# A change to a kernel

A Trainium2 kernel in raw Bass. Each change is traced through the code before it is run; then its result is given, and at the end why.

## The inputs

From the reference program:

~~~python
kernel_name = 'mk_prb_d2_jaxref_r8_bd7df1'
~~~

The reference program's inputs, by name, type and shape:

~~~text
L0_attn_x: float32 [8, 256, 128]
L0_attn_Wq: float32 [128, 128]
L0_attn_bq: float32 [128]
L0_attn_Wk: float32 [128, 128]
L0_attn_bk: float32 [128]
L0_attn_Wv: float32 [128, 128]
L0_attn_bv: float32 [128]
L0_attn_Wo: float32 [128, 128]
L0_attn_bo: float32 [128]
L0_ffn_Wr: float32 [128, 8]
L0_ffn_W1: float32 [8, 128, 512]
L0_ffn_b1: float32 [8, 512]
L0_ffn_W2: float32 [8, 512, 128]
L0_ffn_b2: float32 [8, 128]
L1_attn_Wq: float32 [128, 128]
L1_attn_bq: float32 [128]
L1_attn_Wk: float32 [128, 32]
L1_attn_bk: float32 [32]
L1_attn_Wv: float32 [128, 32]
L1_attn_bv: float32 [32]
L1_attn_Wo: float32 [128, 128]
L1_attn_bo: float32 [128]
L1_ffn_ln_scale: float32 [128]
L1_ffn_ln_bias: float32 [128]
L1_ffn_router_w: float32 [8, 128]
L1_ffn_router_b: float32 [8]
L1_ffn_up_w: float32 [8, 512, 128]
L1_ffn_up_b: float32 [8, 512]
L1_ffn_down_w: float32 [8, 128, 512]
L1_ffn_down_b: float32 [8, 128]
~~~

## The kernel

This version passes the check below. Parts that the changes do not touch are left out, as marked.

~~~python
from contextlib import ExitStack
import numpy as np
import concourse.bass as bass
from concourse import mybir
F32 = mybir.dt.float32
F32R = mybir.dt.float32r
BF16 = mybir.dt.bfloat16
U32 = mybir.dt.uint32
ALU = mybir.AluOpType
ACT = mybir.ActivationFunctionType
AX = mybir.AxisListType
P = 128
NB, T, C = 8, 256, 128
NT = NB * T // P
TPB = T // P
NH, HD = 16, 8
NKV = 4
E0, H0 = 8, 512
CAP = int(T / E0 * 1.25)
NSLOT = E0 * CAP
GCH = [(0, 3), (3, 3), (6, 2)]
E1, H1 = 8, 512
# ... lines 23 to 26 left out
NROW = NTILE * P
GRP = 4
NGRP = (NTILE + GRP - 1) // GRP
SCALE = float(HD) ** -0.5
# ... lines 31 to 38 stand in the diff
CO_I8 = 4 * P + 2 * T
CO_IN = CO_I8 + E0
CO_SEL = CO_IN + CAP
CO_THR = CO_SEL + 4
# ... lines 43 to 49 stand in the diff
CO_LN = CO_RW + E1
CO_UB = CO_LN + 2
NCONST = CO_UB + 2 * (KS + 16) + KS + 4 + 4 + HC
def constants(w):
# ... lines 54 to 62 left out
    for row in range(P):
        i = row % HD
        a, b = (cos, sin) if i < HD // 2 else (sin, cos)
        t[row, CO_C:CO_C + T] = a[i % (HD // 2)]
        t[row, CO_S:CO_S + T] = b[i % (HD // 2)]
# ... lines 68 to 77 stand in the diff
    for a in range(2):
        t[:, CO_BQ + 2 + a] = halves(w["L1_attn_bq"], a)
        t[0:NKV * HD, CO_BQ + 4 + a] = halves(w["L1_attn_bk"], a)
    t[:, CO_B1:CO_B1 + E0 * HC] = w["L0_ffn_b1"].reshape(E0 * HC, P).T
# ... lines 82 to 90 left out
def layer_weights(w):
    q1, k1 = w["L1_attn_Wq"], w["L1_attn_Wk"]
    return [np.concatenate([w["L0_attn_Wq"], w["L0_attn_Wk"], w["L0_attn_Wv"], w["L0_attn_Wo"], w["L0_ffn_Wr"]], axis=1),
            np.concatenate([halves(q1, 0), halves(q1, 1), halves(k1, 0), halves(k1, 1), w["L1_attn_Wv"], w["L1_attn_Wo"]],
# ... lines 95 to 100 stand in the diff
    for t in range(2 * NB + 3):
        a, b, c, d = (divmod(x, NB) if 0 <= x < 2 * NB else None for x in (t, t - 1, t - 2, t - 3))
        g, e = (x if 0 <= x < NB else None for x in (t - 3, t - 4))
        def add(kind, batch, *rest):
            if batch is not None:
                plan.append((kind, *batch, *rest))
        def ffn0(kind, batch, *rest):
            if batch is not None:
                plan.append((kind, 0, batch, *rest))
        def layer1(kind, batch):
# ... lines 111 to 120 stand in the diff
            if t == 1 and u == 0:
                plan += [("cum",), ("keys",)]
            if t == 3 and u == 0:
                plan.append(("rcon",))
# ... lines 125 to 153 stand in the diff
                plan.append(("r1" + "cd"[u],))
            if t == NB + 4 and u == 4:
                plan.append(("rank",))
            if t == NB + 4 and u == 5:
                plan.append(("slots",))
            if t == NB + 4 and u in (5, 8, 11):
                plan += [("scat", i) for i in range(2 * (u // 3 - 1), 2 * (u // 3 - 1) + 2)]
            if t == NB + 5 and u % 3 == 2:
                plan += [("scat", i) for i in range((6, 9, 11, 14, 16)[u // 3], (6, 9, 11, 14, 16)[u // 3 + 1])]
            if NB + 6 <= t < NB + 9 and u % 3 == 2:
                k = 4 * (t - NB - 6) + u // 3
                plan += [("back", i) for i in range(NT * k // 12, NT * (k + 1) // 12)]
            if t == NB + 8 and u in (6, 8):
                plan.append(("yc", u // 2 - 3))
            if t == NB + 9 and u in (0, 2, 4, 6, 7, 9):
                plan.append(("yc", {0: 2, 2: 3, 4: 4, 6: 5, 7: 6, 9: 7}[u]))
            if u == 4:
# ... lines 171 to 200 stand in the diff
            plan.append(("moe",))
    return plan
def nat_unit(v):
    return (0, range(2 * v, 2 * v + 2)) if v < 2 else (1, range(v - 2, v - 1))
UP_BANKS, TURN_BANKS, DOWN_BANKS = ("N0", "N1", "S0"), ("M0", "S1"), ("P0", "M1")
FFN_BANKS = "N0 N1 S0 S1 M0 M1".split()
# ... lines 207 to 256 left out
def build(nc, w, table, wp_d, moe_d, out):
    ctx = ExitStack()
    with ctx:
        def sb(name, shape, dt=F32):
            return ctx.enter_context(nc.sbuf_tensor(name, shape, dt))
        def sem(name):
            return ctx.enter_context(nc.semaphore(name))
        def dram(name, shape):
            return nc.dram_tensor(name, shape, F32, kind="Internal").ap()
        X = sb("X", [P, NT, C])
        XN = sb("XN", [P, NT, C])
        XT = sb("XT", [P, NT * P])
        K = sb("consts", [P, NCONST])
        ident, ones = K[:, CO_ID:CO_ID + P], K[:, CO_ONE:CO_ONE + P]
        cosr, sinr = K[:, CO_C:CO_C + T], K[:, CO_S:CO_S + T]
        identb, maskb, trib, oneb = (sb(n, [P, P], BF16) for n in ("identb", "maskb", "trib", "oneb"))
# ... lines 273 to 282 left out
        b1T, b2T = K[:, CO_B1:CO_B1 + E0 * HC], K[:, CO_B2:CO_B2 + E0]
        upb = K[:, CO_UB:NCONST]
        ucol = [sb(f"ucol{i}", [P, HC]) for i in range(2)]
        d2row = sb("d2row", [E1, C])
        rw, lns, lnb = K[:, CO_RW:CO_RW + E1], K[:, CO_LN:CO_LN + 1], K[:, CO_LN + 1:CO_LN + 2]
# ... lines 288 to 295 left out
        stats2, mv2 = sb("stats2", [P, NT, 6]), sb("mv2", [P, NT, 2])
        rstd2 = sb("rstd2", [P, NT])
        XQ = sb("XQ", [P, 4, T], F32R)
        ROT = [sb(f"ROT{i}", [P, 4, T]) for i in range(2)]
# ... lines 300 to 307 stand in the diff
        rcp = sb("rcp", [P, TPB, NH])
        ON = sb("ON", [P, TPB, C])
        ONT = sb("ONT", [P, T])
# ... lines 311 to 331 left out
        DM = late(6656, TPB * NSLOT).rearrange("p (q e n) -> p q e n", q=TPB, e=E0)
        GM = late(7296, TPB * NSLOT).rearrange("p (q e n) -> p q e n", q=TPB, e=E0)
# ... lines 334 to 346 left out
        E_XT = [late(7168 + P * i, P) for i in range(2)]
        gT = [LATE[0:E1, 7424 + 512 * i:7424 + 512 * (i + 1)] for i in range(2)]
        names = "N0 N1 S0 S1 P0 P1 M0 M1".split()
# ... lines 350 to 356 stand in the diff
        va_ok, zero_ok, ones_ok = sem("va_ok"), sem("zero_ok"), sem("ones_ok")
        mv_ok, rstd_ok, xn_ok, xt_ok = sem("mv_ok"), sem("rstd_ok"), sem("xn_ok"), sem("xt_ok")
        xbo_ok = sem("xbo_ok")
        dstep = sem("dstep")
        pstep = sem("pstep")
        vpea_ok, vpeb_ok = sem("vpea_ok"), sem("vpeb_ok")
        sel_ok, exin_ok, ex_ok, key_ok, gate_ok, lg_ok, xt0_ok = (
            sem(n) for n in ("sel_ok", "exin_ok", "ex_ok", "key_ok", "gate_ok", "lg_ok", "xt0_ok"))
        qhi_ok, qlo_ok, rot_ok, rsub_ok = sem("qhi_ok"), sem("qlo_ok"), sem("rot_ok"), sem("rsub_ok")
        scr_w = sem("scr_w")
# ... lines 367 to 374 stand in the diff
        x1_ok = sem("x1_ok")
        fw_in = [sem(f"fw_in{i}") for i in range(2)]
        up_full, up_free, h_ok, y_full, y_ok = (sem(n) for n in ("up_full", "up_free", "h_ok", "y_full", "y_ok"))
        ys_ok, x2_ok, mvb_ok, rstdb_ok, xnb_ok, ybo_ok = (sem(n) for n in ("ys_ok", "x2_ok", "mvb_ok", "rstdb_ok", "xnb_ok", "ybo_ok"))
        lg1_ok = sem("lg1_ok")
        mvc_ok, rstdc_ok, rc_ok, rcin_ok = sem("mvc_ok"), sem("rstdc_ok"), sem("rc_ok"), sem("rcin_ok")
        g1_ok = sem("g1_ok")
        xs_zero, ew_in = sem("xs_zero"), sem("ew_in")
        selx_ok, slot_ok, home_ok, cum_ok = sem("selx_ok"), sem("slot_ok"), sem("home_ok"), sem("cum_ok")
        scat_w = sem("scat_w")
        xs_in, ys_w = ([sem(f"{n}{i}") for i in range(2)] for n in ("xs_in", "ys_w"))
        back_in = [sem(f"back_in{i}") for i in range(4)]
        et_full, et_ok, ew1_ok, ew2_ok, eu_full, eh_ok, ey_full, ey_ok, eu_in = (
            sem(n) for n in ("et_full", "et_ok", "ew1_ok", "ew2_ok", "eu_full", "eh_ok", "ey_full", "ey_ok", "eu_in"))
        gT_full, gT_ok, b2_full, b2_ok = (sem(n) for n in ("gT_full", "gT_ok", "b2_full", "b2_ok"))
        moe_ok, yc_ok = sem("moe_ok"), sem("yc_ok")
        ucol_ok = sem("ucol_ok")
        xh_ok, xl_ok, wh_ok = sem("xh_ok"), sem("xl_ok"), sem("wh_ok")
        out_sem = sem("out_sem")
        prologue = [("xt", 0)]
        plan = attention_plan()
        def seq(L, b):
            return L * NB + b
        def released(use):
            kind = use[0]
            if kind == "xt":
                return xt0_ok, use[1] + 1
            if kind == "moe":
# ... lines 403 to 409 left out
            L, b, n = use[1], use[2], seq(use[1], use[2])
            if kind == "nat":
                return nm_ok, 12 * n + use[3] + 1
            if kind == "st":
                return exp_ok, 12 * n + 3 * use[3] + use[4] + 1
            if kind == "o":
                return ocp_ok, 2 * n + use[3] + 1
            if kind == "otr":
                return on_ok, 2 * n + use[3] + 1
# ... lines 419 to 425 stand in the diff
                return {"py": ys_ok, "po": x2_ok, "px": xt_ok, "pl": lg1_ok}[kind], b + 1
            return {"ott": (ont_ok, n + 1), "proj": (x1_ok, n + 1), "val": (val_ok, n + 1), "dsm": (xd_ok, b + 1)}[kind]
        def back(L, b, k):
            n = seq(L, b) - k
            return n // NB, n % NB
        before, filled, last_use, count = {}, {}, {}, dict.fromkeys(names, 0)
        def lay(plan):
            for item in plan:
                for n, use in bank_uses(item):
                    if (n, use) in filled:
                        continue
                    before[n, use] = last_use.get(n)
                    last_use[n] = use
                    if use[0] in ("moe", "ffn"):
                        continue
                    if use[0] == "o":
                        filled[n, use] = pv_ok, 4 * seq(use[1], use[2]) + 2 * use[3] + 2
# ... lines 443 to 446 left out
        def await_free(eng, n, use):
            if before[n, use] is not None:
                eng.wait_ge(*released(before[n, use]))
        def await_full(eng, n, use):
            eng.wait_ge(*filled[n, use])
        x_d = w["L0_attn_x"].rearrange("b (q p) c -> p (b q) c", p=P)
        out_d = out.rearrange("b (q p) c -> p (b q) c", p=P)
        def row(name):
            return w[name].rearrange("(a c) -> a c", a=1)
        def down_rows(name, n):
            return row(name).broadcast_to((P, n))
        block = ctx.enter_context(nc.Block())
        @block.sync
        def _(sp):
            sp.dma_start(X[:, 0:4, :], x_d[:, 0:4, :]).then_inc(x0_in, 16)
            sp.dma_start(K[:, 0:P], table[:, 0:P]).then_inc(id_in, 16)
            sp.dma_start(X[:, 4:NT, :], x_d[:, 4:NT, :]).then_inc(x_in, 16)
            def stack(L, b):
                n, s = seq(L, b), seq(L, b) % NSTK
                rows = P if L == 0 else NKV * HD
                xq = XQ[:].bitcast(F32)
                sp.wait_ge(qlo_ok, n + 1)
                sp.dma_start(scr[L][b][0][:, 0:2, :], xq[:, 0:1, :].broadcast_to((P, 2, T))).then_inc(scr_w, 16)
                sp.dma_start(scr[L][b][0][:, 2, :], xq[:, 1, :]).then_inc(scr_w, 16)
# ... lines 471 to 482 stand in the diff
                      .then_inc(stk_in[s], 16)
                    if L == 0:
                        sp.dma_start(stk[rows, KS:, :].rearrange("x (c r) t -> x r c t", r=4)[:, r],
                                     scr[L][b][1].rearrange("(r c d) s t -> r (d s) c t", r=4, d=HD)[r])\
                          .then_inc(stk_in[s], 16)
# ... lines 488 to 503 stand in the diff
                        stack(*item[1:])
                    if item[0] == "mrow":
                        mrow(*item[1:])
            def ffn():
                with sp.Fori(2, E0 - 1, 2) as e0:
                    for i in range(2):
                        sp.wait_ge(y_full, e0 + (i - 1))
                        sp.dma_start(F_W[i][:, 0:H0], w["L0_ffn_W1"][bass.ds(e0 + i, 1)].rearrange("a p n -> (a p) n"))\
                          .then_inc(fw_in[i], 16)
                        sp.dma_start(F_W[i][:, H0:].rearrange("p (m c) -> p m c", m=HC),
                                     w["L0_ffn_W2"][bass.ds(e0 + i, 1)].rearrange("a (m p) c -> p (a m) c", p=P))\
                          .then_inc(fw_in[i], 16)
            def load_group(g):
                n = min(GRP, NTILE - GRP * g)
                if g >= 2:
                    sp.wait_ge(et_full, GRP * (g - 1))
                sp.dma_start(E_X[g % 2][:, 0:n, :],
                             xs[P * GRP * g:P * (GRP * g + n)].rearrange("(j p) c -> p j c", p=P)).then_inc(xs_in[g % 2], 16)
            def store_group(g):
                n = min(GRP, NTILE - GRP * g)
                sp.wait_ge(ey_ok, GRP * g + n)
                sp.dma_start(ysl[P * GRP * g:P * (GRP * g + n)].rearrange("(j p) c -> p j c", p=P),
                             E_Y[g % 2][:, 0:n, :]).then_inc(ys_w[g % 2], 16)
            def moe():
                sp.wait_ge(scat_w, 16 * 2 * NT)
# ... lines 529 to 536 left out
            for e in range(2):
                sp.dma_start(F_W[e][:, 0:H0], w["L0_ffn_W1"][e]).then_inc(fw_in[e], 16)
                sp.dma_start(F_W[e][:, H0:].rearrange("p (m c) -> p m c", m=HC),
                             w["L0_ffn_W2"][e].rearrange("(m p) c -> p m c", p=P)).then_inc(fw_in[e], 16)
            at, to = plan.index(("ffn",)), plan.index(("moe",))
            attention(plan[first:at])
            ffn()
            sp.wait_ge(va_ok, NV)
            sp.dma_start(xs.rearrange("(j p) c -> p j c", p=P), zero[:, None, :].broadcast_to((P, NTILE, C))).then_inc(xs_zero, 16)
# ... lines 546 to 548 left out
            for tc in range(4):
                sp.wait_ge(yc_ok, 2 * tc + 2)
                sp.wait_ge(x1_ok, NB + 2 * tc + 2)
                sp.dma_start(out_d[:, 4 * tc:4 * tc + 4, :], X[:, 4 * tc:4 * tc + 4, :]).then_inc(out_sem, 16)
            sp.wait_ge(out_sem, 64)
        @block.gpsimd
        def _(pool):
            pool.memset(mhalf[:], -0.5).then_inc(pstep, 1)
            def zeros(i):
                pool.memset(STK[i][0:QK_ROWS, KS:, :].bitcast(F32), 0.0).then_inc(zero_ok, 1)
# ... lines 559 to 573 left out
            pool.tensor_tensor(X[:], X[:], bob[0][:, None, :].broadcast_to((P, NT, C)), ALU.add).then_inc(xbo_ok, 1)
# ... lines 575 to 579 left out
            def mask(L, b, g):
                n = 4 * seq(L, b) + g
                pool.wait_ge(exp_ok, 3 * (n + 1))
                diag = [PT[:, g, 0:2, :].rearrange("k r (i q) -> k (r i) q", i=2)[:, :, 0:P],
# ... lines 584 to 588 left out
            def gated(b):
                if b > 0:
                    await_full(pool, "M0", ("gt", 0, b - 1, 1))
                pool.wait_ge(dm_ok, NB + b + 1)
# ... lines 593 to 635 left out
            for item in plan:
# ... lines 637 to 642 left out
                if item[0] == "back":
# ... lines 644 to 652 left out
        @block.scalar
        def _(act):
            act.dma_start(WP[0][:], wp_d[0]).then_inc(w_in, 16)
# ... lines 656 to 665 stand in the diff
                act.activation(XT[:, 512 * i:512 * (i + 1)], bank[n][:], ACT.Copy).then_inc(xt0_ok, 1)
            act.wait_ge(k_in, 16)
            copy_xt0(0)
# ... lines 669 to 674 left out
            def high(L, b):
                n, i = seq(L, b), b % 2
                if n >= 1:
                    act.wait_ge(scr_w, 64 * n)
                if L == 0:
                    await_full(act, "M1", ("qk", L, b))
                    act.activation(XQ[:, 0, :], bank["M1"][:, 0:T], ACT.Identity, bias=bcol[:, 0:1])
                    act.activation(XQ[:, 2, :], bank["M1"][:, T:2 * T], ACT.Identity, bias=bcol[:, 1:2])\
                        .then_inc(qhi_ok, 1)
                else:
                    act.wait_ge(rsub_ok, b + 1)
                    act.activation(XQ[:, 0, :], ROT[i][:, 0, :], ACT.Copy)
                    act.activation(XQ[0:32, 2, :], ROT[i][0:32, 2, :], ACT.Copy).then_inc(qhi_ok, 1)
            def exps(L, b, g, r):
                n, u = 4 * seq(L, b) + g, 3 * g + r
                s = f"S{u % 2}"
                if r == 0 and n >= 4:
# ... lines 692 to 703 stand in the diff
                    await_full(act, "P1", ("otr", *back(L, b, 1), 1))
                p = f"P{h}"
                await_full(act, p, ("o", L, b, h))
                act.activation(OT[:, 512 * h:512 * (h + 1)], bank[p][:], ACT.Copy).then_inc(ocp_ok, 1)
            def copy_ont(L, b):
                n = seq(L, b)
                await_full(act, "P0", ("ott", L, b))
                if n >= 1:
                    await_full(act, "P1", ("proj", *back(L, b, 1)))
                act.activation(ONT[:], bank["P0"][:, 0:T], ACT.Copy).then_inc(ont_ok, 1)
            def copy_xd(b):
                await_full(act, "M0", ("dsm", 0, b))
                act.activation(xd[:, b, :, :].rearrange("c e n -> c (e n)"), bank["M0"][:, 0:NSLOT], ACT.Copy)\
                    .then_inc(xd_ok, 1)
            def copy_gt(b, k):
                if k == 0:
                    await_full(act, "M1", ("gt", 0, b, 0))
                    if b >= 2:
                        await_full(act, f"M{b % 2}", ("po", 1, b - 2))
# ... lines 723 to 725 left out
                else:
                    await_full(act, "M0", ("gt", 0, b, 1))
# ... lines 728 to 730 left out
            def copy_ys(b):
                await_full(act, f"M{b % 2}", ("py", 1, b))
                if b >= 1:
                    await_full(act, f"M{(b - 1) % 2}", ("po", 1, b - 1))
# ... lines 735 to 739 left out
            def copy_xt(b):
                await_full(act, f"M{b % 2}", ("px", 1, b))
                act.activation(XT[:, T * b:T * (b + 1)], bank[f"M{b % 2}"][:, 0:T], ACT.Copy).then_inc(xt_ok, 1)
            def ffn():
                with act.Fori(0, E0 - 1, 2) as e0:
                    for i in range(2):
                        act.activation(ucol[i][:], b1T[:, bass.ds((e0 + i) * HC, HC)], ACT.Copy).then_inc(ucol_ok, 1)
                        act.wait_ge(ucol_ok, e0 + (i + 1))
                        for m in range(HC):
                            act.wait_ge(up_full, HC * (e0 + i) + (m + 1))
                            act.activation(F_H[i][:, NSLOT * m:NSLOT * (m + 1)],
                                           bank[f"{'NS'[m // 2]}{m % 2}"][:, 0:NSLOT], ACT.Relu,
                                           bias=ucol[i][:, m:m + 1]).then_inc(h_ok, 1)
            def expert_weights(e):
                at = expert_home(e)
                act.dma_start(EW[:, at:at + 4, :].rearrange("p a t -> p (a t)"), moe_d[e]).then_inc(ew_in, 16)
            def gate_rows():
                for g in range(4):
# ... lines 758 to 760 left out
                    act.activation(gT[g % 2], bank[f"N{g % 2}"][0:E1, :], ACT.Copy).then_inc(gT_ok, 1)
            def moe():
                gate_rows()
                for j in range(NTILE):
# ... lines 765 to 768 left out
                    for m in range(HC):
                        act.activation(E_H[j % 2][:, P * m:P * (m + 1)], bank[UP_BANKS[j % 3]][:, P * m:P * (m + 1)],
                                       ACT.Gelu, bias=ucol[j % 2][:, m:m + 1]).then_inc(eh_ok, 1)
                act.wait_ge(eh_ok, HC * NTILE)
                act.sem_inc(moe_ok, 1)
            def attention(plan):
                for item in plan:
                    k = item[0]
# ... lines 777 to 788 stand in the diff
                        max_high(*item[1:])
                    if k == "ocp":
                        copy_o(*item[1:])
                    if k == "oev":
# ... lines 793 to 813 left out
        def _(dve):
# ... lines 815 to 860 left out
            def route():
                await_full(dve, "P0", ("lg",))
# ... lines 863 to 873 left out
                dve.tensor_tensor(dlt[:], lg[:], top[:, :, 0:1].broadcast_to((P, NT, E0)), ALU.subtract)\
# ... lines 875 to 878 left out
                dve.tensor_tensor(gate[:], ex[:], rz[:, :, None].broadcast_to((P, NT, E0)), ALU.mult).then_inc(gate_ok, 1)
            def keys():
                await_full(dve, "P1", ("cum",))
                dve.scalar_tensor_tensor(out=key[:].rearrange("p a e -> p (a e)"), in0=bank["P1"][:, 0:NT * E0],
                                         scalar=1.0, in1=sel[:].rearrange("p a e -> p (a e)"),
                                         op0=ALU.add, op1=ALU.mult).then_inc(key_ok, 1)
                dve.wait_ge(key_ok, 1)
# ... lines 886 to 897 stand in the diff
                n, i = seq(L, b), b % 2
                dve.wait_ge(qhi_ok, n + 1)
                if L == 0:
                    for j in range(2):
                        last = dve.scalar_tensor_tensor(out=XQ[:, 2 * j + 1, :], in0=bank["M1"][:, j * T:(j + 1) * T],
                                                        scalar=bcol[:, j:j + 1], in1=XQ[:, 2 * j, :].bitcast(F32),
                                                        op0=ALU.add, op1=ALU.subtract)
                    last.then_inc(qlo_ok, 1)
                else:
                    for j, rows in ((0, P), (2, NKV * HD)):
                        last = dve.tensor_tensor(XQ[0:rows, j + 1, :], ROT[i][0:rows, j, :],
                                                 XQ[0:rows, j, :].bitcast(F32), ALU.subtract)
                    last.then_inc(qlo_ok, 1)
            def rotary(b):
                i = b % 2
                if b >= 2:
                    dve.wait_ge(qlo_ok, NB + b - 1)
                dve.wait_ge(rc_ok, 1)
                for j, (n, rows, col) in enumerate((("M1", P, 2), ("M0", NKV * HD, 4))):
                    await_full(dve, n, ("qk", 1, b))
                    for a, tab in ((0, cosr), (1, sinr)):
                        last = dve.scalar_tensor_tensor(out=ROT[i][0:rows, 2 * j + a, :],
                                                        in0=bank[n][0:rows, a * T:(a + 1) * T],
                                                        scalar=bcol[0:rows, col + a:col + a + 1], in1=tab[0:rows, :],
                                                        op0=ALU.add, op1=ALU.mult)
                last.then_inc(rot_ok, 1)
            def values(L, b):
                n = seq(L, b)
                nk = NH if L == 0 else NKV
                await_full(dve, "M0", ("val", L, b))
# ... lines 928 to 930 left out
                if n >= NV:
                    dve.wait_ge(pv_ok, 4 * (n - NV + 1))
                dve.tensor_tensor(VA[n % NV][:, :, 0:nk, 0:HD],
# ... lines 934 to 943 stand in the diff
                for q in range(TPB):
                    await_full(dve, f"P{q}", ("otr", L, b, q))
                    o = bank[f"P{q}"][:].rearrange("q (h w) -> q h w", w=32)
                    link(dve.reciprocal(rcp[:, q, :, None], o[:, :, HD:HD + 1]))
                    if n >= 1 and q == 0:
                        await_full(dve, "P0", ("ott", *back(L, b, 1)))
                    dve.tensor_tensor(ON[:, q, :].rearrange("q (h d) -> q h d", h=NH), o[:, :, 0:HD],
                                      rcp[:, q, :, None].broadcast_to((P, NH, HD)), ALU.mult).then_inc(on_ok, 1)
            def residual(L, b):
                n = seq(L, b)
                await_full(dve, "P1", ("proj", L, b))
                if L == 0:
                    dve.wait_ge(xbo_ok, 1)
                else:
                    dve.wait_ge(ybo_ok, b + 1)
                    yc = sum(1 for x in plan[:plan.index(("res", 1, b))] if x[0] == "yc")
                    if yc > 0:
                        dve.wait_ge(yc_ok, yc)
                dve.tensor_tensor(X[:, 2 * b:2 * b + 2, :], bank["P1"][:, 0:T].rearrange("q (t c) -> q t c", t=2),
                                  X[:, 2 * b:2 * b + 2, :], ALU.add).then_inc(x1_ok, 1)
            def dispatch(b, again):
                if not again and b > 0:
                    await_full(dve, "M0", ("dsm", 0, b - 1))
                if again:
                    dve.wait_ge(xd_ok, NB)
# ... lines 969 to 974 left out
            def router_constants():
# ... lines 976 to 978 left out
                await_full(dve, "M0", ("rcon",))
                dve.tensor_copy(rc[:, 0, :], bank["M0"][:, 0:E1])
                dve.tensor_tensor(rc[:, 1, :], bank["M0"][:, E1:2 * E1], rbb[:], ALU.add).then_inc(rc_ok, 1)
            def combine(b):
                s = slice(2 * b, 2 * b + 2)
                await_full(dve, f"M{b % 2}", ("po", 1, b))
                dve.wait_ge(x1_ok, b + 1)
# ... lines 986 to 1008 left out
            def logits(b):
# ... lines 1010 to 1012 left out
                await_full(dve, f"M{b % 2}", ("pl", 1, b))
# ... lines 1014 to 1017 left out
                dve.tensor_tensor(ex[:, s, :], bank[f"M{b % 2}"][:, 0:2 * E1].rearrange("p (a e) -> p a e", e=E1), dlt[:, s, :],
                                  ALU.subtract).then_inc(lg1_ok, 1)
# ... lines 1020 to 1037 left out
            def slots():
# ... lines 1039 to 1042 left out
                await_full(dve, "M0", ("rank",))
                dve.tensor_copy(cumt, bank["M0"][:, 0:(NT + 1) * E1].rearrange("p (i e) -> p i e", e=E1)).then_inc(cum_ok, 1)
                dve.wait_ge(cum_ok, 1)
                many = cmp[:, 0:NT, :].rearrange("p j e -> p (j e)").rearrange("p (e j) -> p e j", e=E1)
# ... lines 1047 to 1072 left out
            def moe():
                dve.wait_ge(home_ok, 1)
                dve.wait_ge(ew_in, 16 * E1)
                def weights(j, at):
                    if j >= 2:
                        dve.wait_ge(eu_full, j - 1)
                    dve.tensor_copy(E_W1[j % 2].rearrange("p (a t) -> p a t", a=2), EW[:, bass.ds(at, 2), :]).then_inc(ew1_ok, 1)
                    if j >= 2:
                        dve.wait_ge(eh_ok, HC * (j - 1))
                    dve.tensor_copy(ucol[j % 2][:], upb[:, bass.ds(at, HC)]).then_inc(eu_in, 1)
# ... lines 1083 to 1086 left out
                    dve.tensor_copy(E_W2[j % 2].rearrange("p (a t) -> p a t", a=2), EW[:, bass.ds(at + 2, 2), :]).then_inc(ew2_ok, 1)
                def evict(j):
                    g = j // GRP
                    dve.wait_ge(ey_full, j + 1)
                    if g >= 2:
                        dve.wait_ge(ys_w[g % 2], 16 * (g // 2))
                    dve.tensor_copy(E_Y[g % 2][:, j % GRP, :], bank[DOWN_BANKS[j % 2]][:, 0:C]).then_inc(ey_ok, 1)
                for g in range(4):
                    dve.wait_ge(b2_full, g + 1)
                    last = dve.tensor_tensor(X[:, 4 * g:4 * g + 4, :], bank[f"S{g % 2}"][:].rearrange("q (t c) -> q t c", t=4),
                                             X[:, 4 * g:4 * g + 4, :], ALU.add)
                    last.then_inc(b2_ok, 1)
                for j in range(NTILE):
                    at = dve.value_load(home[0:1, j:j + 1], min_val=expert_home(0), max_val=expert_home(E1 - 1))
                    weights(j, at)
# ... lines 1102 to 1108 left out
            def add_experts(b):
                dve.wait_ge(back_in[b // 2], 16 * 8)
                dve.wait_ge(x1_ok, sum(1 for x in plan[:plan.index(("yc", b))] if x[0] == "res"))
# ... lines 1112 to 1174 left out
        def _(pe):
            mm = pe.matmul
            M0, M1 = bank["M0"], bank["M1"]
# ... lines 1178 to 1192 left out
            def cum():
                await_free(pe, "P1", ("cum",))
# ... lines 1195 to 1201 left out
            def qk(L, b):
                x = XT[:, T * b:T * (b + 1)]
                if L == 0:
                    await_free(pe, "M1", ("qk", L, b))
                    for j in range(2):
                        last = mm(M1[:, T * j:T * (j + 1)], Wqk0[:, j, :], x, start=True, stop=True)
                    last.then_inc(full["M1"], 1)
                else:
                    await_free(pe, "M1", ("qk", L, b))
                    await_free(pe, "M0", ("qk", L, b))
                    pe.wait_ge(f_in, 16 * 5)
                    for j in range(2):
                        last = mm(M1[:, T * j:T * (j + 1)], WqAB[:, j, :], x, start=True, stop=True)
                    last.then_inc(full["M1"], 1)
                    for j in range(2):
                        last = mm(M0[0:32, T * j:T * (j + 1)], WkAB[:, j, :], x, start=True, stop=True)
                    last.then_inc(full["M0"], 1)
            def val(L, b):
                n = C if L == 0 else NKV * HD
                await_free(pe, "M0", ("val", L, b))
                for q in range(TPB):
# ... lines 1223 to 1271 stand in the diff
                bk = f"P{g // 2}"
                if g % 2 == 0:
                    await_free(pe, bk, ("o", L, b, g // 2))
                if g == 0:
# ... lines 1276 to 1278 left out
                for kt in range(2):
                    for c in range(4):
                        head = 4 * g + c if L == 0 else g
                        o = bank[bk][32 * c:32 * c + 32, T * (g % 2) + P * kt:T * (g % 2 + 1)]
# ... lines 1283 to 1294 stand in the diff
                pe.wait_ge(ocp_ok, 2 * n + 2)
                for q in range(TPB):
                    await_free(pe, f"P{q}", ("otr", L, b, q))
                    for g in range(4):
                        last = pe.transpose(bank[f"P{q}"][:, P * g:P * (g + 1)],
                                            OT[:, T * g + P * q:T * g + P * (q + 1)], ident)
                    last.then_inc(full[f"P{q}"], 1)
            def ott(L, b):
                n = seq(L, b)
                await_free(pe, "P0", ("ott", L, b))
                pe.wait_ge(on_ok, 2 * n + 2)
                for q in range(TPB):
                    last = pe.transpose(bank["P0"][:, P * q:P * (q + 1)], ON[:, q, :], ident)
                last.then_inc(full["P0"], 1)
            def proj(L, b):
                n = seq(L, b)
                await_free(pe, "P1", ("proj", L, b))
# ... lines 1312 to 1315 left out
            def dsm(b):
                await_free(pe, "M0", ("dsm", 0, b))
# ... lines 1318 to 1324 left out
            def gt(b, k):
                bk = "M1" if k == 0 else "M0"
                await_free(pe, bk, ("gt", 0, b, k))
                pe.wait_ge(gm_ok, b + 1)
                for j, (e, ne) in enumerate(GCH[:2] if k == 0 else GCH[2:]):
                    at, n = e * CAP, ne * CAP
# ... lines 1331 to 1334 left out
            def rcon():
                await_free(pe, "M0", ("rcon",))
                pe.wait_ge(rcin_ok, 2)
                mm(M0[:, 0:E1], ones, rwS[:], start=True, stop=True)
                mm(M0[:, E1:2 * E1], ones, rwB[:], start=True, stop=True).then_inc(full["M0"], 1)
            def slots_out(b):
                m = f"M{b % 2}"
                await_free(pe, m, ("py", 1, b))
# ... lines 1343 to 1346 left out
            def combine(b):
                m = f"M{b % 2}"
                await_free(pe, m, ("po", 1, b))
# ... lines 1350 to 1355 left out
            def xt(b):
                m = f"M{b % 2}"
                await_free(pe, m, ("px", 1, b))
# ... lines 1359 to 1362 left out
            def logits(b):
                m = f"M{b % 2}"
                await_free(pe, m, ("pl", 1, b))
# ... lines 1366 to 1370 left out
            def rank():
                await_free(pe, "M0", ("rank",))
# ... lines 1373 to 1375 left out
                for i in range(NT):
                    mm(o[:, i + 1:, :], oneb[:], selb[:, i:i + 1, :].broadcast_to((P, NT - i, E1)), start=(i == 0), stop=False,
                       skip_group_check=True)
                mm(o[:, 1:, :], trib[:], selb[:, 1:, :], start=False, stop=True, skip_group_check=True).then_inc(full["M0"], 1)
            def moe():
                for n in MOE_BANKS:
                    await_free(pe, n, ("moe",))
# ... lines 1383 to 1393 left out
                def turn(j):
# ... lines 1395 to 1400 left out
                    pe.transpose(bank[TURN_BANKS[j % 2]][:, 0:P], E_X[j // GRP % 2][:, j % GRP, :], ident).then_inc(et_full, 1)
# ... lines 1402 to 1436 left out
            def ffn():
                for n in FFN_BANKS:
                    await_free(pe, n, ("ffn",))
                pe.wait_ge(xd_ok, NB)
# ... lines 1441 to 1504 left out
~~~

## The check

Each version is built for the chip and then run in the instruction-level simulator with its race detector on. The run must end, and the outputs must be finite and agree with the reference within bounds. A version can fail by a data race, a semaphore race, a deadlock, NaN or inf, wrong values, a read of memory that it has not written, or a refusal by the build. The simulator fills memory that was never written with NaN and refuses most reads of bytes that still belong to an earlier tile.

## Change 1, to the kernel above

~~~diff
--- before.py
+++ after.py
@@ -31,8 +31,8 @@
 NEG = -1e30
 NSTK = 3
 NV = 3
-WARM = [(), ()]
 QK_ROWS, ST_ROWS = 96, 104
+MBLK = 6
 KS = 4
 CO_ID, CO_MASK, CO_TRI, CO_ONE = 0, P, 2 * P, 3 * P
 CO_C, CO_S = 4 * P, 4 * P + T
@@ -43,7 +43,9 @@
 CO_PRE = CO_THR + NT
 CO_J = CO_PRE + E1 * E1
 CO_STEP = CO_J + NTILE
-CO_BQ = CO_STEP + E1
+CO_QM = CO_STEP + E1
+CO_KM = CO_QM + T
+CO_BQ = CO_KM + T
 CO_B1 = CO_BQ + 6
 CO_B2 = CO_B1 + E0 * HC
 CO_RW = CO_B2 + E0
@@ -68,10 +70,19 @@
     t[:, CO_I8:CO_I8 + E0] = np.arange(E0)
     t[:, CO_IN:CO_IN + CAP] = np.arange(1, CAP + 1)
     for r in range(4):
-        t[QK_ROWS + 2 * r:QK_ROWS + 2 * r + 2, CO_SEL + r] = 1.0
+        t[[QK_ROWS + r, QK_ROWS + 4 + r], CO_SEL + r] = 1.0
     t[:, CO_THR:CO_THR + NT] = P * np.arange(NT)
     t[:, CO_PRE:CO_PRE + E1 * E1] = (np.arange(E1)[None, :] < np.arange(E1)[:, None]).reshape(-1)
     t[:, CO_J:CO_J + NTILE] = np.arange(NTILE)
+    for i in range(P):
+        for j in range(-(-P // MBLK)):
+            row, at = ST_ROWS + j, i % MBLK
+            if i // MBLK == j:
+                t[row, [CO_KM + i, CO_KM + P + i]] = 2.0 ** (22 * at - 107)
+                if at < MBLK - 1:
+                    t[row, [CO_QM + i, CO_QM + P + i]] = -2.0 ** (103 - 22 * at)
+            elif i // MBLK < j:
+                t[row, [CO_QM + i, CO_QM + P + i]] = -2.0 ** 124
     home = [expert_home(e) for e in range(E1)]
     t[:, CO_STEP:CO_STEP + E1] = np.append(np.diff(home), 0)
     t[:, CO_BQ], t[:, CO_BQ + 1] = w["L0_attn_bq"], w["L0_attn_bk"]
@@ -95,6 +106,7 @@
                            axis=1)]
 def expert_home(e):
     return (e // 3) * (KS + 16) + KS + 4 + 4 * (e % 3)
+ST_AT = 4
 FFN_AFTER, MOE_AFTER = 2, 13
 def attention_plan():
     plan = []
@@ -111,10 +123,12 @@
             if batch is not None:
                 plan.append((kind, 1, batch))
         for u in range(12):
-            if u == 0:
+            early = t == 0
+            if u == (0 if early else 2):
                 add("qk", a)
+            if a and u == (0 if early else 2 + a[0]):
                 add("hi", a)
-            if a and u == a[0]:
+            if a and u == (0 if early else 3 + a[0]):
                 add("lo", a)
             if t == 0 and u < 2:
                 plan += [("xt", i) for i in ((1,), (2, 3))[u]]
@@ -125,29 +139,41 @@
             if t in (1, 2) and u % 3 == 1:
                 ffn0("disp", 4 * (t - 1) + u // 3)
             add("nat", b, u)
-            add("st", c, u // 3, u % 3)
+            s, v = (c, u - ST_AT) if u >= ST_AT else (d, u + 12 - ST_AT)
+            add("st", s, v // 3, v % 3)
             add("max", b, u)
-            add("exp", c, u // 3, u % 3)
-            if u % 3 == 2:
-                add("msk", c, u // 3)
+            add("exp", s, v // 3, v % 3)
+            if v % 3 == 2:
+                add("msk", s, v // 3)
             if t in (1, 2) and u % 3 == 2:
                 ffn0("dsm", 4 * (t - 1) + u // 3)
                 ffn0("dse", 4 * (t - 1) + u // 3)
             if t in (10, 11) and u % 3 == 0:
                 plan.append(("ew", 4 * (t - 10) + u // 3))
             if u == 0:
+                add("mxt", c)
+                add("mrow", c)
+                add("pv", d, 0)
+            if u == 1:
+                add("pv", d, 1)
+            if u == 2:
+                add("ocp", d, 0)
+            if u == 3:
+                add("pv", d, 2)
+            if u == 4:
                 add("pv", d, 3)
-            if u == 1:
-                add("mxt", c, 1)
-                add("mrow", c, 1)
+            if u == (1 if early else 5):
                 add("stack", a)
+            if u == (2 if early else 5):
+                add("val", a)
+            if u == 5:
                 add("ocp", d, 1)
-            if u == 2:
-                add("val", a)
-            if u == 3:
+            if u == (3 if early else 6):
                 add("vev", a)
+            if u == 7:
                 add("otr", d)
                 add("norm", d)
+            if u == 3:
                 if t == 0:
                     plan += [("lg",), ("route",)]
             if t == NB + 4 and u in (0, 1):
@@ -171,30 +197,22 @@
                 layer1("py", e)
                 ffn0("disp", g)
                 ffn0("gm", g)
-            if u == 5:
-                add("ott", d)
+            if u == 7:
                 layer1("po", e)
-            if u == 6:
-                add("oev", d)
-                add("mxt", b, 0)
-                add("mrow", b, 0)
-            if u == 7:
-                add("proj", d)
             if u == 8:
-                add("res", d)
-                add("pv", c, 0)
                 ffn0("gt", g, 0)
                 ffn0("gte", g, 0)
             if u == 9:
-                add("pv", c, 1)
+                add("ott", d)
                 layer1("px", e)
                 ffn0("gt", g, 1)
                 ffn0("gte", g, 1)
             if u == 10:
-                add("ocp", c, 0)
+                add("oev", d)
                 layer1("pl", e)
             if u == 11:
-                add("pv", c, 2)
+                add("proj", d)
+                add("res", d)
         if t == FFN_AFTER:
             plan.append(("ffn",))
         if t == MOE_AFTER:
@@ -300,8 +318,8 @@
         with ExitStack() as under:
             STK = [under.enter_context(nc.sbuf_tensor(f"STK{i}", [P, KS + 16, T], F32R)) for i in range(NSTK)]
         EW = sb("EW", [P, NSTK * (KS + 16), T])
-        NM = [sb(f"NM{i}", [P, 2, TPB, NH // 2]) for i in range(2)]
-        MS = [sb(f"MS{i}", [NH // 2, 2, T], F32R) for i in range(2)]
+        NM = [sb(f"NM{i}", [P, TPB, NH]) for i in range(2)]
+        MS = sb("MS", [NH, 2, T], F32R)
         PT = sb("PT", [P, 4, 3, 512])
         VA = [sb(f"VA{i}", [P, TPB, NH, 32]) for i in range(NV)]
         OT = sb("OT", [P, 4 * T])
@@ -350,7 +368,7 @@
         bank = {n: ctx.enter_context(nc.psum_tensor(f"ps_{n}", [P, 512], F32)) for n in names}
         scr = [[dram(f"scr{L}_{b}", (2, P, 3, T)) for b in range(NB)] for L in range(2)]
         xs, ysl = dram("xs", (NROW, C)), dram("ysl", (NROW, C))
-        scm = [[[dram(f"scm{L}_{b}_{h}", (NH // 2, 2, T)) for h in range(2)] for b in range(NB)] for L in range(2)]
+        scm = [[dram(f"scm{L}_{b}", (2, NH, T)) for b in range(NB)] for L in range(2)]
         full = {n: sem(f"full_{n}") for n in names}
         x0_in, x_in, k_in, w_in, wo_in, f_in = (sem(n) for n in ("x0_in", "x_in", "k_in", "w_in", "wo_in", "f_in"))
         const_ok, id_in, mv0_ok, rstd0_ok = sem("const_ok"), sem("id_in"), sem("mv0_ok"), sem("rstd0_ok")
@@ -367,8 +385,8 @@
         stk_in = [sem(f"stk_in{i}") for i in range(NSTK)]
         val_ok = sem("val_ok")
         nm_ok, mhi_ok, mlo_ok = sem("nm_ok"), sem("mhi_ok"), sem("mlo_ok")
-        scm_w = [sem(f"scm_w{i}") for i in range(2)]
-        m_in = [[sem(f"m_in{i}{h}") for h in range(2)] for i in range(NSTK)]
+        scm_w = sem("scm_w")
+        m_in = [sem(f"m_in{i}") for i in range(NSTK)]
         exp_ok, mask_ok, pv_ok = sem("exp_ok"), sem("mask_ok"), sem("pv_ok")
         ocp_ok, on_ok, ont_ok = sem("ocp_ok"), sem("on_ok"), sem("ont_ok")
         dm_ok, gm_ok, gt_ok, xd_ok = (sem(n) for n in ("dm_ok", "gm_ok", "gt_ok", "xd_ok"))
@@ -419,7 +437,7 @@
             if kind == "qk":
                 return (qlo_ok, n + 1) if L == 0 else (rot_ok, b + 1)
             if kind == "mxt":
-                return mlo_ok, 2 * n + use[3] + 1
+                return mlo_ok, n + 1
             if kind == "gt":
                 return gt_ok, 2 * b + use[3] + 1
             if kind in ("py", "po", "px", "pl"):
@@ -471,12 +489,13 @@
                 sp.dma_start(scr[L][b][1][0:rows, 0:2, :], xq[0:rows, 2:4, :]).then_inc(scr_w, 16)
                 sp.dma_start(scr[L][b][1][0:rows, 2, :], xq[0:rows, 2, :]).then_inc(scr_w, 16)
                 sp.wait_ge(scr_w, 64 * (n + 1))
+                stk = STK[s][:].bitcast(F32)
                 if n >= NSTK:
                     await_full(sp, "S1", ("st", *back(L, b, NSTK), 3, 2))
+                    sp.dma_start(stk[QK_ROWS:ST_ROWS, 0:KS, :], stk[0:ST_ROWS - QK_ROWS, KS + 1:KS + 2, :]
+                                 .broadcast_to((ST_ROWS - QK_ROWS, KS, T))).then_inc(stk_in[s], 16)
                 else:
                     sp.wait_ge(zero_ok, n + 1)
-                    sp.wait_ge(ones_ok, n + 1)
-                stk = STK[s][:].bitcast(F32)
                 for r in range(4):
                     rows = slice(24 * r, 24 * r + 24)
                     sp.dma_start(stk[rows, 0:KS, :], scr[L][b][0].rearrange("(r c d) s t -> r (d s) c t", r=4, d=HD)[r])\
@@ -488,16 +507,13 @@
                     else:
                         sp.dma_start(stk[rows, KS + r, :], scr[L][b][1][0:NKV * HD].rearrange("(r d) s t -> r (d s) t", d=HD)[r])\
                           .then_inc(stk_in[s], 16)
-            def mrow(L, b, h):
-                n = 2 * seq(L, b) + h
+            def mrow(L, b):
+                n = seq(L, b)
                 sp.wait_ge(mlo_ok, n + 1)
-                sp.dma_start(scm[L][b][h], MS[h][:].bitcast(F32)).then_inc(scm_w[h], 16)
-                sp.wait_ge(scm_w[h], 16 * (seq(L, b) + 1))
-                for p in range(2):
-                    r = 2 * h + p
-                    sp.dma_start(STK[seq(L, b) % NSTK][QK_ROWS + 2 * r:QK_ROWS + 2 * r + 2, 0:KS, :].bitcast(F32),
-                                 scm[L][b][h].rearrange("(p c) s t -> p s c t", p=2)[p])\
-                      .then_inc(m_in[seq(L, b) % NSTK][h], 16)
+                sp.dma_start(scm[L][b].rearrange("s h t -> h s t"), MS[:].bitcast(F32)).then_inc(scm_w, 16)
+                sp.wait_ge(scm_w, 16 * (n + 1))
+                sp.dma_start(STK[n % NSTK][QK_ROWS:ST_ROWS, 0:KS, :].bitcast(F32),
+                             scm[L][b].rearrange("s (r c) t -> (s r) c t", c=KS)).then_inc(m_in[n % NSTK], 16)
             def attention(plan):
                 for item in plan:
                     if item[0] == "stack":
@@ -656,10 +672,14 @@
             act.dma_start(K[:, P:], table[:, P:]).then_inc(k_in, 16)
             act.dma_start(bvb[0][:], down_rows("L0_attn_bv", C)).then_inc(wo_in, 16)
             act.dma_start(bob[0][:], down_rows("L0_attn_bo", C)).then_inc(wo_in, 16)
-            def ones_rows(i):
-                act.activation(STK[i][QK_ROWS:ST_ROWS, KS:, :].rearrange("x (c r) t -> x c r t", r=4),
-                               K[QK_ROWS:ST_ROWS, None, CO_SEL:CO_SEL + 4, None].broadcast_to((ST_ROWS - QK_ROWS, 4, 4, T)), ACT.Copy)\
-                    .then_inc(ones_ok, 1)
+            def constant_rows(i):
+                act.activation(STK[i][QK_ROWS:P, 0:KS, :], K[QK_ROWS:P, None, CO_QM:CO_QM + T].broadcast_to((P - QK_ROWS, KS, T)),
+                               ACT.Copy)
+                for r in range(4):
+                    last = act.activation(STK[i][QK_ROWS:P, KS:, :].rearrange("x (c r) t -> x r c t", r=4)[:, r],
+                                          K[QK_ROWS:P, None, CO_KM:CO_KM + T].broadcast_to((P - QK_ROWS, 4, T)), ACT.Identity,
+                                          bias=K[QK_ROWS:P, CO_SEL + r:CO_SEL + r + 1])
+                last.then_inc(ones_ok, 1)
             def copy_xt0(i):
                 n = f"{'NNSS'[i]}{i % 2}"
                 await_full(act, n, ("xt", i))
@@ -692,12 +712,12 @@
                     act.wait_ge(pv_ok, n - 3)
                 await_full(act, s, ("st", L, b, g, r))
                 act.activation(PT[:, g, r, :], bank[s][:], ACT.Exp, scale=SCALE).then_inc(exp_ok, 1)
-            def max_high(L, b, h):
-                n = 2 * seq(L, b) + h
-                if n >= 2:
-                    act.wait_ge(scm_w[h], 16 * seq(L, b))
-                await_full(act, "M1", ("mxt", L, b, h))
-                act.activation(MS[h][:, 0, :], bank["M1"][0:NH // 2, 0:T], ACT.Copy).then_inc(mhi_ok, 1)
+            def max_high(L, b):
+                n = seq(L, b)
+                if n >= 1:
+                    act.wait_ge(scm_w, 16 * n)
+                await_full(act, "M1", ("mxt", L, b))
+                act.activation(MS[:, 0, :], bank["M1"][0:NH, 0:T], ACT.Copy).then_inc(mhi_ok, 1)
             def copy_o(L, b, h):
                 n = seq(L, b)
                 if n >= 1 and h == 0:
@@ -777,12 +797,12 @@
                     if k == "hi":
                         high(*item[1:])
                         if item[1:] == (0, 0):
-                            ones_rows(0)
+                            constant_rows(0)
                     if k == "xt":
                         copy_xt0(item[1])
                     if k == "lg":
-                        ones_rows(1)
-                        ones_rows(2)
+                        constant_rows(1)
+                        constant_rows(2)
                     if k == "exp":
                         exps(*item[1:])
                     if k == "mrow":
@@ -886,12 +906,12 @@
             def row_max(L, b, u):
                 n = seq(L, b)
                 if u == 0 and n >= 2:
-                    await_full(dve, "M1", ("mxt", *back(L, b, 2), 1))
+                    await_full(dve, "M1", ("mxt", *back(L, b, 2)))
                 h = u // 6
                 qt, slots = nat_unit(u % 6)
                 s = f"N{u % 2}"
                 await_full(dve, s, ("nat", L, b, u))
-                dve.tensor_reduce(NM[b % 2][:, h, qt, :].rearrange("q (p c) -> q c p", p=2)[:, slots[0]:slots[-1] + 1, :],
+                dve.tensor_reduce(NM[b % 2][:, qt, 8 * h:8 * h + 8].rearrange("q (p c) -> q c p", p=2)[:, slots[0]:slots[-1] + 1, :],
                                   bank[s][:].rearrange("q (c p k) -> q c p k", c=len(slots), p=2), AX.X, ALU.max, negate=True)\
                     .then_inc(nm_ok, 1)
             def low(L, b):
@@ -934,10 +954,9 @@
                                   bank["M0"][:, 0:TPB * nk * HD].rearrange("k (t h d) -> k t h d", t=TPB, h=nk),
                                   bvb[L][:, 0:nk * HD].rearrange("k (h d) -> k h d", h=nk)[:, None, :, :]
                                   .broadcast_to((P, TPB, nk, HD)), ALU.add).then_inc(val_ok, 1)
-            def max_low(L, b, h):
-                n = 2 * seq(L, b) + h
-                dve.wait_ge(mhi_ok, n + 1)
-                dve.tensor_tensor(MS[h][:, 1, :], bank["M1"][0:NH // 2, 0:T], MS[h][:, 0, :].bitcast(F32), ALU.subtract)\
+            def max_low(L, b):
+                dve.wait_ge(mhi_ok, seq(L, b) + 1)
+                dve.tensor_tensor(MS[:, 1, :], bank["M1"][0:NH, 0:T], MS[:, 0, :].bitcast(F32), ALU.subtract)\
                     .then_inc(mlo_ok, 1)
             def normalise(L, b):
                 n = seq(L, b)
@@ -1223,49 +1242,44 @@
                     last = mm(M0[:, n * q:n * (q + 1)], XT[:, T * b + P * q:T * b + P * (q + 1)], Wv[L],
                               start=True, stop=True)
                 last.then_inc(full["M0"], 1)
-            def keep_clock(s):
-                mm(s[:], identb[:], maskb[:, None, :].broadcast_to((P, 4, P)), start=True, stop=True,
-                   skip_group_check=True)
             def k_slots(L, c, r, n):
                 at = KS + (4 * c if L == 0 else 0) + r
                 return slice(at, at + n)
             def nat(L, b, u):
                 h = u // 6
                 qt, slots = nat_unit(u % 6)
-                many, w_ = 2 * len(slots), 256 // len(slots)
+                w_ = 256 // len(slots)
                 s = bank[f"N{u % 2}"]
                 await_free(pe, f"N{u % 2}", ("nat", L, b, u))
                 if u == 0:
+                    pe.wait_ge(ones_ok, min(seq(L, b) + 1, NSTK))
                     pe.wait_ge(stk_in[seq(L, b) % NSTK], stack_in_count(L, b))
-                if u % 12 in WARM[L]:
-                    keep_clock(s)
-                diag = s[:].rearrange("q (h k) -> q h k", h=many)[:, :, w_ - P:w_]
-                mm(diag, identb[:], maskb[:, None, :].broadcast_to((P, many, P)), start=True, stop=False,
-                   skip_group_check=True)
                 stk = STK[seq(L, b) % NSTK]
+                q, k = slice(P * qt, P * (qt + 1)), slice(w_ - P, w_)
                 for i, c in enumerate(slots):
-                    last = mm(s[:, 2 * w_ * i:2 * w_ * (i + 1)], stk[0:QK_ROWS, c, P * qt:P * (qt + 1)],
-                              stk[0:QK_ROWS, k_slots(L, c, 2 * h, 2), 0:w_], start=False, stop=True, skip_group_check=True)
+                    o = s[:, 2 * w_ * i:2 * w_ * (i + 1)].rearrange("q (h k) -> q h k", h=2)
+                    if qt > 0:
+                        mm(o[:, :, 0:P], stk[0:QK_ROWS, c, q], stk[0:QK_ROWS, k_slots(L, c, 2 * h, 2), 0:P], start=True, stop=True)
+                    last = mm(o[:, :, k], stk[:, c, q], stk[:, k_slots(L, c, 2 * h, 2), k], start=True, stop=True)
                 last.then_inc(full[f"N{u % 2}"], 1)
             def stack_in_count(L, b):
-                return 128 * (seq(L, b) // NSTK + 1)
+                return 128 + 144 * (seq(L, b) // NSTK)
             def m_in_count(L, b):
-                return 32 * (seq(L, b) // NSTK + 1)
+                return 16 * (seq(L, b) // NSTK + 1)
             def st(L, b, g, r):
                 u = 3 * g + r
                 s = bank[f"S{u % 2}"]
                 await_free(pe, f"S{u % 2}", ("st", L, b, g, r))
-                if r == 0 and g % 2 == 0:
-                    pe.wait_ge(m_in[seq(L, b) % NSTK][g // 2], m_in_count(L, b))
+                if r == 0 and g == 0:
+                    pe.wait_ge(m_in[seq(L, b) % NSTK], m_in_count(L, b))
                 slots = range(2 * r, 2 * r + 2) if r < 2 else range(KS)
                 n = 512 // len(slots)
                 stk = STK[seq(L, b) % NSTK]
                 kt = 0 if r < 2 else 1
-                rows = slice(0, QK_ROWS + 4 * (g // 2 + 1))
                 m = 1 if L == 0 else len(slots)
                 for i, c in list(enumerate(slots))[::m]:
-                    last = mm(s[:, n * i:n * (i + m)], stk[rows, k_slots(L, c, g, 1), P * kt:P * (kt + 1)],
-                              stk[rows, c:c + m, T - n:T], start=True, stop=True)
+                    last = mm(s[:, n * i:n * (i + m)], stk[0:ST_ROWS, k_slots(L, c, g, 1), P * kt:P * (kt + 1)],
+                              stk[0:ST_ROWS, c:c + m, T - n:T], start=True, stop=True)
                 last.then_inc(full[f"S{u % 2}"], 1)
             def pv(L, b, g):
                 n = seq(L, b)
@@ -1283,12 +1297,12 @@
                         pr = PT[:, g, c // 2, T * (c % 2):T * (c % 2 + 1)] if kt == 0 else PT[:, g, 2, P * c:P * (c + 1)]
                         last = mm(o, va[:, kt, head, :], pr, start=(kt == 0), stop=(kt == 1))
                 last.then_inc(pv_ok, 1)
-            def mxt(L, b, h):
+            def mxt(L, b):
                 n = seq(L, b)
-                await_free(pe, "M1", ("mxt", L, b, h))
-                pe.wait_ge(nm_ok, 12 * n + 6 * (h + 1))
+                await_free(pe, "M1", ("mxt", L, b))
+                pe.wait_ge(nm_ok, 12 * n + 12)
                 for q in range(TPB):
-                    last = pe.transpose(M1[0:8, P * q:P * (q + 1)], NM[b % 2][:, h, q, :], ident)
+                    last = pe.transpose(M1[0:NH, P * q:P * (q + 1)], NM[b % 2][:, q, :], ident)
                 last.then_inc(full["M1"], 1)
             def otr(L, b):
                 n = seq(L, b)
~~~

### Trace

1. Hunks in order.
- Constants: `WARM` goes, `MBLK = 6` comes; `CO_QM`, `CO_KM` add 2T columns to `K`.
- `constants`: `CO_SEL` moves to rows 96+r and 100+r; mask factors fill rows 104 up.
- Plan: `qk`, `hi`, `lo`, `stack`, `val`, `vev`, `st`, `exp`, `msk`, `pv`, `ocp`, `otr`, `norm`, `ott`, `oev`, `proj`, `res`, `mxt`, `mrow`, `po` move (M0, M1, P0, P1, S0, S1).
- `NM` is reshaped; `MS`, `scm`, `scm_w`, `m_in` lose their half index.
- `released`: `mxt` gives `mlo_ok, n + 1`.
- `stack`: zeroing DMA on `stk_in`, `ones_ok` wait removed; `mrow`: two DMAs.
- `ones_rows` becomes `constant_rows`; `max_high`, `row_max`, `max_low`, `nat`, `st`, `mxt` follow.

2. Mask arithmetic. 22 blocks use rows 104 to 125. For a key in a later block the product is -2^124 · 2^(22·at-107) = -2^(17+22·at), at most 2^127 in size, so finite. Within a block it is -2^(22(ak-aq)-4): one key later gives -2^18, the diagonal -2^-4, earlier keys -2^-26 or smaller. A query with at=5 needs no in-block entry, as no later key exists there. Does the -0.0625 on the diagonal spoil the result? It reaches only the row maximum; `st` reads `stk[0:ST_ROWS, ...]`, rows 0 to 103, without mask rows. The maximum is a shift that cancels in the normalisation.

3. Are all 128 rows of `stk[:, c, q]` written? Rows 0 to 95 of slots 0:4 come from the stack DMAs; key slots have the pool memset on `0:QK_ROWS` plus those DMAs. Rows 96 to 127 of both come from `constant_rows`, rows 126 and 127 included. ScalarE waits `k_in` 16 before all of this. For the key side, `CO_KM` is zero on rows 96–103 and the bias is `CO_SEL + r`; below that the bias is zero and KM remains. `nat` waits `ones_ok` for min(n+1, 3), which replaces the wait removed from `stack`; the stack DMAs touch only rows below 96 on first use.

4. Reuse, n=3: rows 96–103 hold batch 0's maxima, and `nat` needs zero there. The DMA copies `stk[0:8, KS+1]`. Slot 5 is c=0, r=1; its DMA rows are 24 to 47 in both layers, so rows 0–7 retain the memset zeros. The DMA follows `await_full(sp, "S1", ("st", *back(L, b, NSTK), 3, 2))`, so the last read is done. Count: eight DMAs give 128, later rounds 144; `128 + 144 * (n // NSTK)` matches the full sum. The next round cannot add early, because its issue follows that round's `nat` and `st`.

5. Does `mrow` overwrite rows still read by `nat`? `mxt` waits `nm_ok` 12n+12, all twelve reductions; then `mhi_ok`, `mlo_ok`, then SP. The zeroing DMA was awaited by `nat` through `stk_in`, so the two writes are ordered too. `st` waits `m_in` 16·(n//3+1), one DMA per use.

6. Head layout. `NM[:, qt, 8h + 4p + c]` is head 4(2h+p)+c. `mxt` transposes [128,16] into `M1[0:16, ...]`. `scm` is (s, h, t); `"s (r c) t -> (s r) c t"` has r step 1024 and s step 4096 = 4·1024, so the merge is regular. Partition 96+4s+r holds hi or lo of group r, matching the moved `CO_SEL`. The single `MS` is protected by `act.wait_ge(scm_w, 16 * n)`; VectorE's write follows `mhi_ok`.

7. PSUM in `nat`: each matmul is a start/stop pair of its own. For qt=0, k=0:128, four 128-column outputs fill the bank; for qt=1, 0:128 and 128:256 of each head fill it. The Trainium skill's PSUM page says a starting matmul clears bits over the bank but not data, so neighbours survive.

8. Space: `K` grows 2048 bytes per partition; `MS` falls from two to one 2048-byte buffer. The sum is unchanged.

9. Schedule for batch x. `nat` tick x+1; `mxt`/`mrow` x+2, u=0; `st` u=4..11, then tick x+3, u=0..3. `pv` 0 to 3 at u=0,1,3,4 of x+3; `exp`+`msk` of group 3 end at u=3, before `pv` 3. `exp(x+1,0,0)` at u=4 needs `pv_ok` for `pv(x,0)`, issued at u=0; groups 1 and 2 at u=7 and 10 likewise. P banks: `ocp` 0 at u=2, `ocp` 1 at 5, `otr`/`norm` 7, `ott` 9, `oev` 10, `proj`/`res` 11, then `pv` again. Each release precedes the next claim in plan order.

10. `stack(a)` at u=5 needs the same slot's `st(d)`, ended at u=3. `vev` at u=6 needs `pv(d,3)`, issued at u=4. `NM[b % 2]` reuse waits `mxt` two batches back, issued a tick earlier. First tick: qk, hi, lo at u=0, stack 1, val 2, vev 3; `lg` at u=3 writes slots 1 and 2 before tick 1 uses them.

11. Bank M0/M1: M1 has `mxt` at u=0, released by VectorE at the same u, then `qk` at 2. M0 at tick 12: `rank` u=4, now followed by `val(1,4)` u=5, whose `await_free` waits for `slots` at u=5 on VectorE. Could VectorE be waiting on PE past `val`? Before `slots` it meets `max(b,5)`, whose `nat` PE issues before `val`; `vev` is u=6. The printed part of `slots` waits only for `rank`; its lines 1039–1042 are left out. At tick e+4, `py` u=4, `val` 5, `vev` 6, `po` 7 alternate with evictions between; no cycle shows.

12. `EW` aliases `STK`, with the experts' homes in slots 8–19, and `expert_weights` has no wait. Batch 7 of layer 0, in `STK[1]`, now ends at tick 10, u=3 rather than tick 9. Expert 3, the first homed there, is loaded at tick 10, u=9; ScalarE has already passed `await_full` of the last `st` of batch 7 for its exponentials. Experts 0–2 use `STK[0]`, last used by batch 6, which ended at tick 9. Layer 1 uses slots 0–7 only, and the expert weights do not touch the zero source in slot 5.

13. `combine` at `po`, tick e+4, needs `res(0,e)`, now tick e+3, u=11: still earlier. `residual` and `add_experts` compute their counts from the plan, so they follow the move. `bank_uses` is left out; the changed `mxt` key rests on it.

14. Weighing: no printed line leads to a failure. The riskiest new access is the full-height read in `nat`, closed by `pe.wait_ge(ones_ok, ...)` and the zeroing DMA counted in `stk_in`. The remaining doubt is the unseen lines around the reordered plan. The forecast is a pass.

Verdict before the run: it passes the check (chance of passing: 80 in 100).

### Result

The version failed with a data race.

~~~text
RaceCondition: Single-core race (core 0)
READ(X) without proper synchronization with prior op WRITE(X) which is DVE instruction #616, but this READ is only synchronized with DVE instructions through #615.
Prior Instruction I-3364 : DVE TensorTensor wait:S[ybo_ok]>=3 out=[dt.float32@X_set+512:[[2048, 128], [1, 256]]] in=[dt.float32@ps_P1_set:[[512, 128], [1, 256]], dt.float32@X_set+512:[[2048, 128], [1, 256]]] op=AluOpType.add  update:S[x1_ok]++1
Current Instruction I-3370 : DVE TensorTensor wait:S[b2_full]>=2 out=[dt.float32@X_set+512:[[2048, 128], [1, 512]]] in=[dt.float32@ps_S1_set:[[512, 128], [1, 512]], dt.float32@X_set+512:[[2048, 128], [1, 512]]] op=AluOpType.add  update:S[b2_ok]++1
~~~

## Trying a fix

VectorE's read of `X` at offset 512, tiles 4 to 7, is `moe`'s `g = 1` addition (I-3370). It is ordered only through #615; #616 (I-3364), whose `ybo_ok` wait of 3 marks `residual(1, 2)`, writes tiles 4 and 5. Program order on VectorE is no completion wait. In the old plan that residual ran at tick 13, u=8; `pv` group 2 at u=11 then claimed P1 and waited `x1_ok` on TensorE, so a later `b2_full` carried the ordering. The change puts `res` at u=11, just before `moe`, and the next `pv` on P1 after it. The three bank tuples of `moe` lack P1. A repair must supply `x1_ok` at VectorE's `moe`; there the move stays. `combine` and `add_experts` already wait on `x1_ok`.

~~~diff
--- before.py
+++ after.py
@@ -1093,4 +1093,5 @@
                 dve.wait_ge(home_ok, 1)
                 dve.wait_ge(ew_in, 16 * E1)
+                dve.wait_ge(x1_ok, sum(1 for x in plan[:plan.index(("moe",))] if x[0] == "res"))
                 def weights(j, at):
                     if j >= 2:
~~~

The plan holds eight layer 0 residuals and three of layer 1 before `moe`, so the wait is for 11, which I-3364 itself completes. VectorE issues all eleven earlier, so no deadlock arises, and later increments follow the wait in program order. No space is added. The remaining risk is ticks 14 to 18, hidden by this stop: P0 now goes from `moe` to `pv`, through a release that is left out. A pass is likely. Chance of passing: 83 in 100.

The patched version passed the check.

The pass confirms that the missing `x1_ok` wait was the fault; the patched version was not run on a chip. It cures the race with a real completion wait and keeps the new plan whole. The wait for 11 also holds the `g = 0` addition, which needs only the residuals of tiles 0 to 3. The guessed risk in the left-out release of P0 did not show. That a repair "must supply `x1_ok` at VectorE's `moe`" was too strict: a wait for `x1_ok` of 11 on TensorE, before the instruction that raises `b2_full` to 2, would also order the read.

## Why change 1 failed

The deciding rule behind the message: a VectorE read of bytes that an earlier VectorE instruction wrote needs a wait or an explicit drain, and queue order does not count. The account of the old path through P1 rests partly on left-out lines: `MOE_BANKS` and the TensorE instructions that raise `b2_full` are not printed.

On a chip (not run) harm is unlikely: the Trainium skill calls back-to-back VectorE read-after-write unsafe, but measured that one intervening VectorE op removes the staleness, and the `g = 0` addition always lies between.

The trace in hindsight. Step 9 stopped short: "`proj`/`res` 11, then `pv` again. Each release precedes the next claim in plan order." It took ordered bank claims to be enough, and never asked what else the old position of `pv(c, 2)` had ordered. Setting the old places of `res` and `pv(c, 2)` against `plan.append(("moe",))`, then reading the addition in `moe` with its lone `dve.wait_ge(b2_full, g + 1)`, would have shown it.

Step 13 did follow the moved `res`, but only into `combine`, `residual` and `add_experts`; it passed over the other accumulation into `X` on VectorE, in `moe`. The last step's "no printed line leads to a failure" falls with it. The deciding arithmetic of steps 2, 4, 8 and 12 holds, and the patched version passes with it untouched.

To carry over. When a schedule change moves a write, or a wait that may have carried its order, list every later reader and writer of that buffer, on the same engine too, and find the wait that reaches each; a bank claim that carried the order may now come after the access.
